# A change to a kernel

A Trainium2 kernel in raw Bass. Each change is traced through the code before it is run; then its result is given, and at the end why.

## The reference

~~~python
import numpy as np
import jax
import jax.numpy as jnp
def _softmax(x, axis=-1):
    return jax.nn.softmax(x, axis=axis)
def _gelu(x):
    return jax.nn.gelu(x, approximate=True)
def _silu(x):
    return jax.nn.silu(x)
def _sigmoid(x):
    return jax.nn.sigmoid(x)
def _layernorm(x, axis=-1, eps=1e-05):
    m = jnp.mean(x, axis=axis, keepdims=True)
    v = jnp.var(x, axis=axis, keepdims=True)
    return (x - m) / jnp.sqrt(v + eps)
def _scatter_add(tgt, idx, src, axis=0):
    return tgt.at[idx].add(src)
def _segment_sum(src, seg, n):
    return jax.ops.segment_sum(src, seg, n)
kernel_name = 'mk_rec_standalone_d1_rec_r8_12985b'
def setup_inputs(seed: int=0):
    np.random.seed(seed)
    _w = jnp.asarray
    def _rec_inputs():
        import jax
        import jax.numpy as jnp
        _rk = jax.random.key(seed)
        r_ids = jax.random.randint(jax.random.fold_in(_rk, 1), (512, 32, 20), 0, 12500, jnp.int32)
        r_lengths = jax.random.randint(jax.random.fold_in(_rk, 2), (512, 32), 0, 21, jnp.int32)
        return (r_ids, r_lengths)
    r_ids, r_lengths = _rec_inputs()
    def _L0_rec_setup():
        import jax, jax.numpy as jnp
        import numpy as np
        B, F, V, L, E = (512, 32, 12500, 20, 64)
        key = jax.random.key(seed)
        k1, k2, k3 = jax.random.split(key, 3)
        ids = jax.random.randint(k1, (B, F, L), 0, V, dtype=jnp.int64)
        lengths = jax.random.randint(k2, (B, F), 0, L + 1, dtype=jnp.int64)
        tables = jax.random.normal(k3, (F, V, E), dtype=jnp.float32) * 0.02
        return {'ids': ids, 'lengths': lengths, 'tables': tables}
    _L0_rec_all = _L0_rec_setup()
    _L0_rec_in = {k: v for k, v in _L0_rec_all.items() if k in ('tables',)}
    del _L0_rec_all
    return {'r_ids': r_ids, 'r_lengths': r_lengths, 'L0_rec_tables': _L0_rec_in['tables']}
def reference(r_ids, r_lengths, L0_rec_tables):
    import jax
    import jax.numpy as jnp
    def _L0_rec_ref(ids, lengths, tables):
        import jax, jax.numpy as jnp
        import numpy as np
        B, F, V, L, E = (512, 32, 12500, 20, 64)
        F_, V_, E_ = tables.shape
        Bq, _, L_ = ids.shape
        flat = tables.reshape(F_ * V_, E_)
        offs = jnp.arange(F_, dtype=ids.dtype)[None, :, None] * V_
        emb = flat[ids + offs]
        mask = (jnp.arange(L_) < lengths[..., None]).astype(emb.dtype)
        pooled = jnp.einsum('bfle,bfl->bfe', emb, mask)
        out = pooled.reshape(Bq, F_ * E_)
        return jnp.nan_to_num(out)
    y = _L0_rec_ref(r_ids, r_lengths, L0_rec_tables)
    return y
_drawn_inputs = setup_inputs
def setup_inputs(seed=0):
    import zlib
    import numpy as np
    out = dict(_drawn_inputs(seed))
    spreads = {}
    factors = {}
    for name, (base, spread) in spreads.items():
        noise = np.random.default_rng([zlib.crc32(name.encode()), seed]).standard_normal(out[name].shape)
        drawn = base * np.exp(spread * noise) if base else spread * noise
        out[name] = jnp.asarray(drawn.astype(out[name].dtype))
    for name, factor in factors.items():
        out[name] = (out[name] * factor).astype(out[name].dtype)
    return out
~~~

## The kernel

This version passes the check below.

~~~python
from contextlib import ExitStack
import concourse.bass as bass
from concourse import mybir
P = 128
M = 18
TRIO = 3
GROUP = 2 * TRIO
SETS = 2
PARTS = 3
CHUNKS = 7
PER_CHUNK = 6
PAIRS = PER_CHUNK // 2
AHEAD = 2
BUFFERS = 8
SLOTS = BUFFERS // 2
PUT_AT = 2
PARTED_AT = {0: 9, 1: 13, 2: 17, 3: 21, 4: 25, 5: 29}
PARTED_BY_VECTOR = {12: 6}
ADDS = (0, 5, 8, 13), (2, 6, 11)
FIRST_ADD = 2, 8
READ_FIRST, READ_SECOND, CLEAN = 1, CHUNKS + 1, CHUNKS + 3
SKIP = 1 << 22
DMA_SCRATCH = 15 * 1024
FMAX = 3.4028234663852886e38
MAGIC = 12582912.0
BYTE_UNIT = 2.0 ** -6
UPPER = 256.0
ALU = mybir.AluOpType
ACT = mybir.ActivationFunctionType
F32 = mybir.dt.float32
F16 = mybir.dt.float16
BF16 = mybir.dt.bfloat16
F8 = mybir.dt.float8e3
I16 = mybir.dt.int16
I32 = mybir.dt.int32
U8 = mybir.dt.uint8
AX_X = mybir.AxisListType.X
def geometry(B, V):
    J = -(-V // P)
    HALF = B // 2
    return J, HALF, 1 + CHUNKS * PER_CHUNK
def build_embedding_bag(nc, ids, lengths, tables, lookup_ids, lookup_lengths, lookup_place, ramps, triangle,
                        out_counted, out_gathered):
    B, F, L = ids.shape
    _, V, E = tables.shape
    J, HALF, GROUPS = geometry(B, V)
    G = F - M
    BLOCKS = B // P
    TILES = BLOCKS * G
    RANKS = TILES * P
    RECORD = L + 1
    WIDE = J * TRIO
    ROOM = -(-WIDE // 4) * 4
    JC = J // CHUNKS
    CE = JC * E
    HALVES = M * 2
    N = HALVES * GROUPS
    P_COLUMNS = GROUPS + 1
    LAST = GROUPS - 1
    EVICTIONS = 1 + CHUNKS * PAIRS
    LAST_BAGS = HALF - LAST * GROUP
    LAST_WORDS = LAST_BAGS // 2
    BODIES = TILES // BUFFERS
    STAGES = 2 * CHUNKS
    assert TILES % BUFFERS == 0 and BUFFERS % 2 == 0 and BODIES > 1
    assert J % CHUNKS == 0 and GROUPS * GROUP >= HALF and PER_CHUNK % 2 == 0 and CHUNKS * PER_CHUNK == LAST
    assert STAGES % AHEAD == 0 and P_COLUMNS % 2 == 0 and L < 32 and LAST_BAGS == 4 and 2 * EVICTIONS % SETS == 0
    assert TRIO * L <= 64 and WIDE <= 512 and HALF == 2 * P and 2 * PARTS * E <= 512
    assert (M - 1) * V + J * P <= F * V and F * V + SKIP < 1 << 24
    table_rows = tables.rearrange("f v e -> (f v) e")
    sorted_records = nc.dram_tensor("sorted_records", (RANKS, RECORD), I32, kind="Internal").ap()
    counted_bags = out_counted.rearrange("(h b) n -> h b n", h=2)
    counted_rows = counted_bags[:, 0:LAST * GROUP].rearrange("h (g x s) n -> g s h x n", x=2, s=TRIO)
    STORES = 2 * TRIO + LAST_WORDS
    added_at = {}
    for f in range(M):
        for stage in ADDS[f % 2]:
            if (f, stage) >= FIRST_ADD and len(added_at) < TILES:
                added_at[f, stage] = len(added_at)
    LEFT = len(added_at)
    with ExitStack() as ctx:
        def sb(name, shape, dt):
            return ctx.enter_context(nc.sbuf_tensor(name, shape, dt))
        def psum(name, shape, dt):
            return ctx.enter_context(nc.psum_tensor(name, shape, dt))
        def sem(name):
            return ctx.enter_context(nc.semaphore(name))
        count_words = [sb(f"counts{h}", [P, J * HALF // 4], I32) for h in range(2)]
        words = [w[:].bitcast(I16).rearrange("p (j w) -> p j w", w=HALF // 2) for w in count_words]
        counts = [w[:].bitcast(F8).rearrange("p (j w x) -> p j w x", w=HALF // 2, x=2) for w in count_words]
        table = sb("table", [P, PARTS, J * E], F32)
        onehot_p = sb("onehot_p", [P, AHEAD, PAIRS + 1, P, 2], BF16)
        onehot_j = sb("onehot_j", [P, AHEAD, PER_CHUNK + 1, ROOM], BF16)
        ramp = sb("ramp", [P, 2 * P + ROOM], F16)
        place = sb("place", [P, 2], F32)
        worth = sb("worth", [P, 2], F16)
        back_a_slot = sb("back_a_slot", [P, 1], F32)
        lane = sb("lane", [P, 1], I32)
        minus_eye = sb("minus_eye", [P, P], BF16)
        p_of = sb("p_of", [P, HALVES, P_COLUMNS], F16)
        j_of = sb("j_of", [P, N], F16)
        pooled = sb("pooled", [P, BLOCKS * E], F32)
        pooled_rows = pooled[:].rearrange("p (h x e) -> p h x e", h=2, x=2)
        row_now = sb("row_now", [P, BUFFERS, RECORD], I32)
        rows = sb("rows", [P, BUFFERS, L * E], F32)
        zeros = sb("zeros", [P, L * E], F32)
        records = sb("records", [P, TILES, RECORD], I32)
        gathered = sb("gathered", [P, BUFFERS * E], F32)
        place_now = sb("place_now", [P, BUFFERS], I32)
        rank = sb("rank", [P, TILES], I32)
        depth = sb("depth", [P, TILES], I32)
        arrival = sb("arrival", [P, TILES], I32)
        is_nan = sb("is_nan", [P, max(BLOCKS, SLOTS) * E], U8)
        FIRST_HALVES = slice(0, 2)
        OTHER_HALVES = slice(2, HALVES)
        def columns(halves):
            return slice(halves.start * GROUPS, halves.stop * GROUPS)
        lookups = rows[:].rearrange("p s n -> p (s n)")
        look_id, look_len = (lookups[:, k * N:(k + 1) * N].bitcast(I32) for k in range(2))
        work_a, work_b = (lookups[:, k * N:(k + 1) * N] for k in range(2, 4))
        scratch = count_words[1][:]
        at = [0]
        def piece(n, dt=I32):
            at[0] += n
            v = scratch[:, at[0] - n:at[0]]
            return v if dt == I32 else v.bitcast(dt)
        id_tile = piece(TILES * L).rearrange("p (k n) -> p k n", k=BLOCKS)
        len_tile = piece(TILES)
        first_row = piece(G * L).rearrange("p (f l) -> p f l", l=L)
        position = piece(G * L).rearrange("p (f l) -> p f l", l=L)
        masked = piece(G * L).rearrange("p (f l) -> p f l", l=L)
        value = piece(L + 1)
        last_rank = piece(TILES)
        length = piece(TILES, F32)
        has = piece((L + 1) * TILES, F32)
        until = piece((L + 1) * TILES, F32)
        before = piece(L + 1, F32)
        shift = piece(L + 1, F32)
        below = piece(L + 1, F32)
        rank_f, depth_f, arrival_f = piece(TILES, F32), piece(TILES, F32), piece(TILES, F32)
        halves = piece(P + L + 1).bitcast(F16)
        tri, has_sum, before_h = halves[:, 0:2 * P], halves[:, 2 * P:2 * P + L + 1], halves[:, 2 * P + L + 1:2 * (P + L + 1)]
        pairs = [psum(f"pairs{s}", [P, 2, 512], F32) for s in range(SETS)]
        rest = psum("rest", [P, 2, 512], F32)
        sums = [psum(f"sums{h}", [P, 512], F32) for h in range(2)]
        ramps_in = sem("ramps_in")
        first_lookups_in = sem("first_lookups_in")
        other_lookups_in = sem("other_lookups_in")
        lookups_read = sem("lookups_read")
        gather_ids_in = sem("gather_ids_in")
        triangle_in = sem("triangle_in")
        iotas_done = sem("iotas_done")
        prepared = sem("prepared")
        zeros_ready = sem("zeros_ready")
        table_in = [sem(f"table_in{c}") for c in range(CHUNKS)]
        rest_done = sem("rest_done")
        eye_ready = sem("eye_ready")
        rest_begun = sem("rest_begun")
        chunk_copied = sem("chunk_copied")
        rest_ready = sem("rest_ready")
        middle_ready = sem("middle_ready")
        low_ready = sem("low_ready")
        low_saved = sem("low_saved")
        parts_ready = sem("parts_ready")
        table_used = sem("table_used")
        onehots_ready = sem("onehots_ready")
        counted = sem("counted")
        counts_saved = sem("counts_saved")
        products_begun = sem("products_begun")
        sums_done = sem("sums_done")
        sums_read = sem("sums_read")
        pooled_scaled = sem("pooled_scaled")
        clean_step = sem("clean_step")
        pooled_ready = sem("pooled_ready")
        pooled_stored = sem("pooled_stored")
        lengths_in = sem("lengths_in")
        length_counts = sem("length_counts")
        ranked = sem("ranked")
        records_ready = sem("records_ready")
        records_out = sem("records_out")
        depths_ready = sem("depths_ready")
        buffer_ready = [sem(f"buffer_ready{k}") for k in range(BUFFERS)]
        rows_in = [sem(f"rows_in{k}") for k in range(BUFFERS)]
        fill_begun = sem("fill_begun")
        added = sem("added")
        gathered_ready = sem("gathered_ready")
        gathered_stored = [sem(f"gathered_stored{x}") for x in range(2)]
        def group(f, h, c, i):
            return f * (2 * GROUPS) + c * PER_CHUNK + (h * GROUPS + i + 1)
        def eviction(f, h, c, q):
            return f * (2 * EVICTIONS) + c * PAIRS + (h * EVICTIONS + q + 1)
        def eviction_at(stage, q):
            return eviction(stage // STAGES, stage // CHUNKS % 2, stage % CHUNKS, q)
        def slot(h, c, q):
            return (h * CHUNKS + c) * PAIRS + q
        by_vector = sorted(PARTED_BY_VECTOR.values())
        begun_in = {u: c for c, u in PARTED_AT.items()}
        PARTED = len(PARTED_AT)
        def parted(f, c):
            return f * PARTED + sorted(PARTED_AT).index(c) + 1
        def halves_of(c):
            return [slice(c * CE + x * CE // 2, c * CE + (x + 1) * CE // 2) for x in range(2)]
        def both_halves(part, c):
            return table[:, part, c * CE:(c + 1) * CE].rearrange("p (x n) -> p x n", x=2)
        def upper_halves(part):
            return table[:, part, :].bitcast(BF16).rearrange("p (n x) -> p n x", x=2)[:, :, 1]
        def lookup_group(c, i):
            return LAST if i < 0 else c * PER_CHUNK + i
        def onehot_set(h, c, i):
            return h % AHEAD if i < 0 else (h * CHUNKS + c) % AHEAD
        def buffer_p(i):
            return (0, 0) if i < 0 else (1 + i // 2, i % 2)
        def pair(h, c, q):
            return pairs[(h * EVICTIONS + c * PAIRS + q + 1) % SETS]
        def sorted_tile(t):
            return TILES - 1 - t // 2 if t % 2 == 0 else t // 2
        def column(t):
            return t % BUFFERS * BODIES + t // BUFFERS
        def known(n, below):
            return isinstance(n, int) and n < below
        block = ctx.enter_context(nc.Block())
        @block.sync
        def _(sp):
            first, other = columns(FIRST_HALVES), columns(OTHER_HALVES)
            sp.dma_start(place[:], lookup_place).then_inc(ramps_in, 16)
            sp.dma_start(look_id[:, first], lookup_ids[:, first]).then_inc(first_lookups_in, 16)
            sp.dma_start(look_len[:, first], lookup_lengths[:, first]).then_inc(first_lookups_in, 16)
            sp.dma_start(ramp[:, 0:2 * P + WIDE], ramps).then_inc(ramps_in, 16)
            def load(f, c):
                src = table_rows[f * V:f * V + J * P, :].rearrange("(p j) e -> p (j e)", j=J)
                sp.dma_start(table[:, 0, c * CE:(c + 1) * CE], src[:, c * CE:(c + 1) * CE]).then_inc(table_in[c], 16)
            def reload(f, c):
                if c < CHUNKS - 1:
                    sp.wait_ge(table_used, (f - 1) * (CHUNKS - 1) + c + 1)
                else:
                    sp.wait_ge(sums_done, 2 * f)
                load(f, c)
            def store(f):
                sp.wait_ge(pooled_ready, f + 1)
                for s in range(TRIO):
                    for h in range(2):
                        sp.dma_start(counted_rows[:, s, h, :, f * E:(f + 1) * E],
                                     pooled_rows[s:LAST * TRIO:TRIO, h]).then_inc(pooled_stored, 16)
                for w, there in enumerate((slice(LAST * GROUP, HALF, 3), slice(LAST * GROUP + 1, HALF - 1))):
                    sp.dma_start(counted_bags[:, there, f * E:(f + 1) * E],
                                 pooled_rows[LAST * TRIO + w:LAST * TRIO + w + 1]).then_inc(pooled_stored, 16)
            def fill_zeros(t):
                sp.dma_start(rows[:, t % BUFFERS, :], zeros[:]).then_inc(buffer_ready[t % BUFFERS], 16)
            def fill_records(t):
                s = sorted_tile(t)
                sp.dma_start(row_now[:, t % BUFFERS, :],
                             sorted_records[s * P:(s + 1) * P, :]).then_inc(buffer_ready[t % BUFFERS], 16)
            def refill(t):
                if t < TILES:
                    sp.wait_ge(added, t - BUFFERS + 1)
                    fill_zeros(t)
                    fill_records(t)
            for c in range(CHUNKS):
                load(0, c)
                if c == 2:
                    sp.dma_start(look_id[:, other], lookup_ids[:, other]).then_inc(other_lookups_in, 16)
                    sp.dma_start(look_len[:, other], lookup_lengths[:, other]).then_inc(other_lookups_in, 16)
            sp.wait_ge(zeros_ready, 1)
            sp.wait_ge(lookups_read, 1)
            for t in range(BUFFERS):
                fill_zeros(t)
            for f in range(1, M):
                for stage in range(STAGES):
                    if (f, stage) in added_at:
                        refill(added_at[f, stage] + BUFFERS)
                    if stage < CHUNKS:
                        reload(f, stage)
                    if (f, stage) == (1, CHUNKS):
                        sp.wait_ge(records_out, 16 * TILES)
                        for t in range(BUFFERS):
                            fill_records(t)
                    if stage == CLEAN + 1:
                        store(f - 1)
            for t in range(LEFT, TILES):
                refill(t + BUFFERS)
            store(M - 1)
            sp.wait_ge(pooled_stored, 16 * STORES * M)
        @block.gpsimd
        def _(pool):
            for out, pattern, base, by in (
                (value, [[1, L + 1]], 0, 0),
                (first_row, [[V, G], [0, L]], M * V, 0),
                (position, [[0, G], [1, L]], 0, 0),
                (records[:, :, L], [[P, TILES]], 0, 1),
                (lane[:], [[1, 1]], 0, 1),
            ) + tuple(
                (last_rank[:, column(k):column(k) + BODIES],
                 [[(sorted_tile(k + BUFFERS) - sorted_tile(k)) * P, BODIES]], sorted_tile(k) * P + P - 1, 0)
                for k in range(BUFFERS)
            ):
                nc.gpsimd.iota(out, pattern=pattern, base=base, channel_multiplier=by).then_inc(iotas_done, 1)
            last_row = pool.to_reg(F * V - 1)
            for k in range(BLOCKS):
                pool.wait_ge(records_ready, k + 1)
                for t in range(k * G, (k + 1) * G):
                    nc.gpsimd.indirect_dma_start(
                        out=sorted_records, out_offset=bass.IndirectOffsetOnAxis(ap=rank[:, t:t + 1], axis=0),
                        in_=records[:, t, :], in_offset=None).then_inc(records_out, 16)
            pool.wait_ge(depths_ready, 1)
            def gather(b, k):
                pool.wait_ge(buffer_ready[k], b * 32 + 32)
                pool.sem_inc(fill_begun, 1)
                n = pool.value_load(depth[0:1, bass.ds(b + column(k), 1)], min_val=1, max_val=L)
                with ExitStack() as deeper:
                    for l in range(L):
                        if l:
                            deeper.enter_context(pool.If(n > l))
                        nc.gpsimd.indirect_dma_start(
                            out=rows[:, k, l * E:(l + 1) * E], out_offset=None, in_=table_rows,
                            in_offset=bass.IndirectOffsetOnAxis(ap=row_now[:, k, l:l + 1], axis=0),
                            bounds_check=last_row, oob_is_err=False).then_inc(rows_in[k], 16)
            def put(b, x):
                pool.wait_ge(gathered_ready, b * 2 + (x + 1))
                pool.sem_inc(fill_begun, 1)
                for k in range(x * SLOTS, (x + 1) * SLOTS):
                    nc.gpsimd.indirect_dma_start(
                        out=out_gathered, out_offset=bass.IndirectOffsetOnAxis(ap=place_now[:, k:k + 1], axis=0),
                        in_=gathered[:, k * E:(k + 1) * E], in_offset=None).then_inc(gathered_stored[x], 16)
            def body(b, first):
                for k in range(BUFFERS):
                    if not first and k % SLOTS == PUT_AT:
                        put(b - 1, k // SLOTS)
                    gather(b, k)
            body(0, True)
            with pool.Fori(1, BODIES) as b:
                body(b, False)
            for x in range(2):
                put(BODIES - 1, x)
                pool.wait_ge(gathered_stored[x], 16 * SLOTS * BODIES)
        @block.scalar
        def _(act):
            act.dma_start(len_tile.rearrange("p (k f) -> p k f", k=BLOCKS),
                          lengths[:, M:F].rearrange("(k p) f -> p k f", p=P)).then_inc(lengths_in, 16)
            act.dma_start(tri, triangle).then_inc(triangle_in, 16)
            act.dma_start(id_tile, ids[:, M:F, :].rearrange("(k p) f l -> p k (f l)", p=P)).then_inc(gather_ids_in, 16)
            def save_counts(f, h, c, q):
                act.wait_ge(counted, eviction(f, h, c, q) + 1)
                if q < 0:
                    dst = words[h][:, :, LAST * TRIO:LAST * TRIO + LAST_WORDS]
                    src = pair(h, c, q)[:, 0, 0:WIDE].rearrange("p (j b) -> p j b", b=TRIO)[:, :, 0:LAST_WORDS]
                else:
                    g = lookup_group(c, 2 * q)
                    dst = words[h][:, :, g * TRIO:(g + 2) * TRIO].rearrange("p j (t b) -> p j t b", t=2)
                    src = pair(h, c, q)[:, :, 0:WIDE].rearrange("p t (j b) -> p j t b", b=TRIO)
                nc.scalar.activation(dst, src, ACT.Copy).then_inc(counts_saved, 1)
            def copy_chunk(f, c):
                if f == 0 and c == min(PARTED_AT):
                    act.wait_ge(rest_begun, 1)
                elif parted(f, c) > 1:
                    act.wait_ge(low_saved, parted(f, c) - 1)
                act.wait_ge(table_in[c], f * 16 + 16)
                nc.scalar.activation(rest[:, :, 0:CE // 2], both_halves(0, c), ACT.Copy).then_inc(chunk_copied, 1)
            def save_middle(f, c):
                act.wait_ge(rest_ready, parted(f, c))
                nc.scalar.activation(both_halves(1, c), rest[:, :, 0:CE // 2], ACT.Copy).then_inc(middle_ready, 1)
            def save_low(f, c):
                act.wait_ge(low_ready, parted(f, c))
                nc.scalar.activation(both_halves(2, c), rest[:, :, 0:CE // 2], ACT.Copy).then_inc(low_saved, 1)
            for f in range(M):
                for h in range(2):
                    save_counts(f, h, 0, -1)
                    for c in range(CHUNKS):
                        for q in range(PAIRS):
                            save_counts(f, h, c, q)
                            u = slot(h, c, q)
                            if u - 2 in begun_in:
                                save_low(f, begun_in[u - 2])
                            if u - 1 in begun_in:
                                save_middle(f, begun_in[u - 1])
                            if u in begun_in:
                                copy_chunk(f, begun_in[u])
        @block.tensor
        def _(pe):
            def count(f, h, c, q):
                n = eviction(f, h, c, q)
                free = n - (SETS - 2 if h == 0 and c == 0 and q < 1 else SETS - 1)
                if not known(free, 1):
                    pe.wait_ge(counts_saved, free)
                for x in range(1 if q < 0 else 2):
                    i = -1 if q < 0 else 2 * q + x
                    pe.wait_ge(onehots_ready, group(f, h, c, i) + 1)
                    s = onehot_set(h, c, i)
                    k, side = buffer_p(i)
                    last = nc.tensor.matmul(pair(h, c, q)[:, x, 0:WIDE], onehot_p[:, s, k, :, side],
                                            onehot_j[:, s, i + 1, 0:WIDE], start=True, stop=True)
                last.then_inc(counted, 1)
            parts = table[:].bitcast(BF16).rearrange("p t (j e x) -> p t j e x", e=E, x=2)
            def multiply(h, j0, j1):
                for j in range(j0, j1):
                    for k in range(HALF // P):
                        last = nc.tensor.matmul(sums[h][:, k * PARTS * E:(k + 1) * PARTS * E],
                                                counts[h][:, j, :, k], parts[:, :, j, :, 1],
                                                start=(j == 0 and k == 0), stop=(j == J - 1), skip_group_check=True)
                if j1 == J:
                    last.then_inc(sums_done, 1)
                elif h == 1 and j1 % JC == 0:
                    last.then_inc(table_used, 1)
            def begin_rest():
                pe.wait_ge(eye_ready, 1)
                pe.wait_ge(ramps_in, 32)
                for x in range(2):
                    last = nc.tensor.matmul(rest[:, x, :], minus_eye[:], ramp[:, 0:512], start=True, stop=True)
                last.then_inc(rest_begun, 1)
            def take_away(part, c, done):
                for x, half in enumerate(halves_of(c)):
                    last = nc.tensor.matmul(rest[:, x, 0:CE // 2], minus_eye[:], upper_halves(part)[:, half],
                                            start=False, stop=True, skip_group_check=True)
                last.then_inc(done, 1)
            def part_table(f, u):
                if u - 2 in begun_in:
                    pe.wait_ge(middle_ready, parted(f, begun_in[u - 2]))
                    take_away(1, begun_in[u - 2], low_ready)
                if u - 1 in begun_in:
                    pe.wait_ge(chunk_copied, parted(f, begun_in[u - 1]))
                    take_away(0, begun_in[u - 1], rest_ready)
            def phase(f, h, with_counts=True, with_products=True):
                if with_counts:
                    count(f, h, 0, -1)
                if with_products:
                    pe.wait_ge(counts_saved, eviction(f, h, 0, -1))
                    free = 2 * f + (h - 1)
                    if not known(free, 1):
                        pe.wait_ge(sums_read, free)
                    pe.sem_inc(products_begun, 1)
                for c in range(CHUNKS):
                    for q in range(PAIRS):
                        if with_counts:
                            count(f, h, c, q)
                        if with_products:
                            if h == 1 and q == 0:
                                if c in PARTED_AT:
                                    pe.wait_ge(low_saved, parted(f, c))
                                else:
                                    pe.wait_ge(parts_ready, f * (CHUNKS - PARTED) + by_vector.index(c) + 1)
                                pe.sem_inc(products_begun, 1)
                            multiply(1 - h, c * JC + q * JC // PAIRS, c * JC + (q + 1) * JC // PAIRS)
                        if with_counts:
                            part_table(f, slot(h, c, q))
            def rank_lengths():
                pe.wait_ge(triangle_in, 16)
                pe.wait_ge(length_counts, 1)
                nc.tensor.matmul(sums[0][:, 0:L + 1], tri[:, 0:P], has_sum, start=True, stop=False)
                nc.tensor.matmul(sums[0][:, 0:L + 1], tri[:, P:2 * P], before_h, start=False, stop=True)
                nc.tensor.matmul(sums[1][:, 0:L + 1], tri[:, P:2 * P], before_h, start=True, stop=True).then_inc(ranked, 1)
            rank_lengths()
            begin_rest()
            phase(0, 0, with_products=False)
            phase(0, 1)
            with pe.Fori(1, M) as f:
                for h in range(2):
                    phase(f, h)
            phase(M, 0, with_counts=False)
        @block.vector
        def _(dve):
            done = [0]
            def step(ins):
                done[0] += 1
                ins.then_inc(prepared, 1)
                dve.wait_ge(prepared, done[0])
            def rows_of_block(k):
                idx = records[:, k * G:(k + 1) * G, 0:L]
                lens = len_tile[:, k * G:(k + 1) * G].unsqueeze(2).to_broadcast([P, G, L])
                if k:
                    dve.wait_ge(records_ready, k)
                nc.vector.tensor_tensor(masked, position, lens, ALU.is_ge)
                step(nc.vector.tensor_tensor(idx, id_tile[:, k, :].rearrange("p (f l) -> p f l", l=L), first_row, ALU.add))
                nc.vector.scalar_tensor_tensor(out=idx, in0=masked, scalar=float(SKIP), in1=idx,
                                               op0=ALU.mult, op1=ALU.add).then_inc(records_ready, 1)
            def by_value(x):
                return x.rearrange("p (v t) -> p v t", t=TILES)
            def over_tiles(x):
                return x.unsqueeze(2).to_broadcast([P, L + 1, TILES])
            def count_lengths():
                step(nc.vector.tensor_scalar(length, len_tile, 0.0, float(L), ALU.max, ALU.min))
                step(nc.vector.tensor_tensor(by_value(has), length.unsqueeze(1).to_broadcast([P, L + 1, TILES]),
                                             over_tiles(value), ALU.is_equal))
                step(nc.vector.tensor_tensor_scan(until, has, has, 0.0, ALU.add, ALU.max))
                ends = by_value(until)[:, :, TILES - 1]
                nc.vector.memset(before[:, 0:1], 0.0)
                step(nc.vector.tensor_copy(before[:, 1:L + 1], ends[:, 0:L]))
                nc.vector.tensor_copy(before_h, before)
                nc.vector.tensor_tensor(has_sum, ends, before, ALU.subtract).then_inc(length_counts, 1)
            def rank_bags():
                dve.wait_ge(ranked, 1)
                step(nc.vector.scalar_tensor_tensor(out=shift, in0=sums[0][:, 0:L + 1], scalar=-1.0, in1=before,
                                                    op0=ALU.add, op1=ALU.subtract))
                nc.vector.tensor_copy(below, sums[1][:, 0:L + 1])
                step(nc.vector.tensor_tensor(by_value(until), by_value(until), over_tiles(shift), ALU.add))
                step(nc.vector.tensor_tensor(until, until, has, ALU.mult))
                step(nc.vector.tensor_reduce(out=rank_f, in_=until.rearrange("p (v t) -> p t v", t=TILES),
                                             axis=AX_X, op=ALU.add))
                nc.vector.tensor_copy(rank[:], rank_f)
            def find_depths():
                fits = has[:, 0:TILES * L].rearrange("p (t l) -> p t l", l=L)
                step(nc.vector.tensor_tensor(fits, below[:, 1:L + 1].unsqueeze(1).to_broadcast([P, TILES, L]),
                                             last_rank.unsqueeze(2).to_broadcast([P, TILES, L]), ALU.is_le))
                step(nc.vector.tensor_reduce(out=depth_f, in_=fits, axis=AX_X, op=ALU.add))
                step(nc.vector.tensor_scalar(depth_f, depth_f, 1.0, None, ALU.max))
                for k in range(BUFFERS):
                    mine = slice(column(k), column(k) + BODIES)
                    nc.vector.tensor_tensor_scan(arrival_f[:, mine], depth_f[:, mine], depth_f[:, mine], 0.0, ALU.add, ALU.max)
                step(nc.vector.tensor_copy(depth[:], depth_f))
                step(nc.vector.tensor_scalar(arrival[:], arrival_f, 16.0, None, ALU.mult))
                dve.sem_inc(depths_ready, 1)
            def columns_of_lookups(halves):
                part = columns(halves)
                a, b = work_a[:, part], work_b[:, part]
                step(nc.vector.tensor_scalar(a, look_id[:, part], 1.0 / J, 0.5 / J - 0.5, ALU.mult, ALU.add))
                step(nc.vector.tensor_scalar(b, a, MAGIC, MAGIC, ALU.add, ALU.subtract))
                nc.vector.tensor_copy(p_of[:, halves, 0:GROUPS], b.rearrange("p (h g) -> p h g", g=GROUPS))
                step(nc.vector.scalar_tensor_tensor(out=a, in0=b, scalar=-float(J), in1=look_id[:, part],
                                                    op0=ALU.mult, op1=ALU.add))
                step(nc.vector.tensor_scalar(b, a, float(TRIO), place[:, 1:2], ALU.mult, ALU.add))
                step(nc.vector.scalar_tensor_tensor(out=j_of[:, part], in0=look_len[:, part], scalar=place[:, 0:1], in1=b,
                                                    op0=ALU.is_gt, op1=ALU.mult))
                last = j_of[:, part].rearrange("p (h g) -> p h g", g=GROUPS)[:, :, LAST]
                step(nc.vector.tensor_scalar(last, last, back_a_slot[:], None, ALU.add))
            def weigh_lookups():
                moved = 2 * L - 0.5
                nc.vector.tensor_scalar(worth[:, 0:1], lane[:], 63.5, UPPER - 1, ALU.is_gt, ALU.mult)
                nc.vector.tensor_scalar(worth[:, 1:2], lane[:], moved, UPPER - 1, ALU.is_gt, ALU.mult)
                step(nc.vector.tensor_scalar(back_a_slot[:], lane[:], moved, None, ALU.is_gt))
                nc.vector.scalar_tensor_tensor(out=back_a_slot[:], in0=lane[:], scalar=63.5, in1=back_a_slot[:],
                                               op0=ALU.is_gt, op1=ALU.subtract)
                step(nc.vector.tensor_scalar(worth[:], worth[:], 1.0, None, ALU.add))
            def negate_eye():
                dve.wait_ge(ramps_in, 32)
                nc.vector.tensor_scalar(minus_eye[:], ramp_twice[:, :, 0], lane[:], -1.0, ALU.is_equal,
                                        ALU.mult).then_inc(eye_ready, 1)
            def prepare(c):
                if c == 0:
                    rank_bags()
                    dve.wait_ge(gather_ids_in, 16)
                if c < BLOCKS:
                    rows_of_block(c)
                elif c == BLOCKS:
                    find_depths()
                elif c == BLOCKS + 1:
                    dve.wait_ge(other_lookups_in, 32)
                    columns_of_lookups(OTHER_HALVES)
                    dve.sem_inc(lookups_read, 1)
            ramp_twice = ramp[:, 0:2 * P].rearrange("p (n x) -> p n x", x=2)
            def single(f, h):
                if f:
                    dve.wait_ge(counted, eviction(f - 1, h, 0, -1) + 1)
                n = (2 * f + h) * GROUPS + LAST
                s = onehot_set(h, 0, -1)
                nc.vector.tensor_scalar(onehot_p[:, s, 0, :, 0], ramp_twice[:, :, 0], p_of[:, 2 * f + h, LAST:LAST + 1], None,
                                        ALU.is_equal)
                nc.vector.tensor_scalar(onehot_j[:, s, 0, :], ramp[:, 2 * P:], j_of[:, n:n + 1], worth[:, 1:2],
                                        ALU.is_equal, ALU.mult).then_inc(onehots_ready, 1)
            def onehots(f, h, c, i):
                n = (2 * f + h) * GROUPS + lookup_group(c, i)
                s = onehot_set(h, c, i)
                if i % 2 == 0:
                    stage = f * STAGES + h * CHUNKS + c
                    if stage >= AHEAD:
                        dve.wait_ge(counted, eviction_at(stage - AHEAD, i // 2) + 1)
                    g = lookup_group(c, i)
                    nc.vector.tensor_tensor(onehot_p[:, s, 1 + i // 2, :, :], ramp_twice,
                                            p_of[:, 2 * f + h, g:g + 2].unsqueeze(1).to_broadcast([P, P, 2]), ALU.is_equal)
                nc.vector.tensor_scalar(onehot_j[:, s, i + 1, :], ramp[:, 2 * P:], j_of[:, n:n + 1], worth[:, 0:1],
                                        ALU.is_equal, ALU.mult).then_inc(onehots_ready, 1)
            cuts = [0]
            def cut_rest(f, c):
                sl = slice(c * CE, (c + 1) * CE)
                dve.wait_ge(table_in[c], f * 16 + 16)
                nc.vector.tensor_tensor(table[:, 1, sl], table[:, 0, sl], upper_halves(0)[:, sl],
                                        ALU.subtract).then_inc(rest_done, 1)
                cuts[0] += 1
            def cut_low(f, c):
                sl = slice(c * CE, (c + 1) * CE)
                dve.wait_ge(rest_done, cuts[0])
                nc.vector.tensor_tensor(table[:, 2, sl], table[:, 1, sl], upper_halves(1)[:, sl],
                                        ALU.subtract).then_inc(parts_ready, 1)
            cleaned = [0]
            def nan_to_num(x):
                w = x.shape[1]
                cleaned[0] += 2
                nc.vector.tensor_tensor(is_nan[:, 0:w], x, x, ALU.not_equal).then_inc(clean_step, 1)
                nc.vector.tensor_scalar(x, x, FMAX, -FMAX, ALU.min, ALU.max).then_inc(clean_step, 1)
                dve.wait_ge(clean_step, cleaned[0])
                return nc.vector.copy_predicated(x, is_nan[:, 0:w], zeros[:, 0:1].to_broadcast([P, w]))
            def read_sums(f, h):
                dve.wait_ge(sums_done, 2 * f + h + 1)
                if h == 0 and f:
                    dve.wait_ge(pooled_stored, f * 16 * STORES)
                nc.vector.tensor_reduce(
                    out=pooled[:, 2 * h * E:2 * (h + 1) * E].rearrange("p (k e) -> p k e", e=E),
                    in_=sums[h][:, 0:2 * PARTS * E].rearrange("p (k t e) -> p k e t", t=PARTS, e=E),
                    axis=AX_X, op=ALU.add).then_inc(sums_read, 1)
            def clean_pooled(f):
                dve.wait_ge(sums_read, 2 * f + 3)
                nc.vector.tensor_scalar(pooled[:], pooled[:], 1.0 / BYTE_UNIT, None, ALU.mult).then_inc(pooled_scaled, 1)
                dve.wait_ge(pooled_scaled, f + 1)
                nan_to_num(pooled[:]).then_inc(pooled_ready, 1)
            def add_rows(t):
                b, k = t // BUFFERS, t % BUFFERS
                if b and k % SLOTS == 0:
                    dve.wait_ge(gathered_stored[k // SLOTS], 16 * SLOTS * b)
                rows_then = dve.value_load(arrival[0:1, column(t):column(t) + 1], min_val=16, max_val=16 * L * BODIES)
                dve.wait_ge(rows_in[k], rows_then)
                nc.vector.tensor_reduce(out=gathered[:, k * E:(k + 1) * E],
                                        in_=rows[:, k, :].rearrange("p (l e) -> p e l", e=E),
                                        axis=AX_X, op=ALU.add)
                nc.vector.tensor_copy(place_now[:, k:k + 1], row_now[:, k, L:L + 1]).then_inc(added, 1)
                if (t + 1) % SLOTS == 0:
                    dve.wait_ge(added, t + 1)
                    x = k // SLOTS
                    nan_to_num(gathered[:, x * SLOTS * E:(x + 1) * SLOTS * E]).then_inc(gathered_ready, 1)
            def chunk(f, h, c):
                stage = h * CHUNKS + c
                if c == 0:
                    single(f, h)
                for i in range(PER_CHUNK):
                    onehots(f, h, c, i)
                    if stage in PARTED_BY_VECTOR and i == 1:
                        cut_rest(f, PARTED_BY_VECTOR[stage])
                    if stage in PARTED_BY_VECTOR and i == 4:
                        cut_low(f, PARTED_BY_VECTOR[stage])
                if f and stage == READ_FIRST:
                    read_sums(f - 1, 0)
                if f and stage == READ_SECOND:
                    read_sums(f - 1, 1)
                if f and stage == CLEAN:
                    clean_pooled(f - 1)
                if (f, stage) in added_at:
                    add_rows(added_at[f, stage])
            nc.vector.memset(ramp[:, 2 * P + WIDE:], 0.0)
            nc.vector.memset(zeros[:], 0.0).then_inc(zeros_ready, 1)
            dve.sem_inc(sums_read, 1)
            dve.wait_ge(iotas_done, 5 + BUFFERS)
            weigh_lookups()
            dve.wait_ge(lengths_in, 16)
            count_lengths()
            negate_eye()
            dve.wait_ge(first_lookups_in, 32)
            columns_of_lookups(FIRST_HALVES)
            for f in range(M):
                for h in range(2):
                    for c in range(CHUNKS):
                        chunk(f, h, c)
                        if f == 0 and h == 0:
                            prepare(c)
            for t in range(LEFT, TILES):
                add_rows(t)
            for h in range(2):
                read_sums(M - 1, h)
            clean_pooled(M - 1)
def kernel(r_ids, r_lengths, L0_rec_tables):
    import numpy as np
    import concourse.bacc as bacc
    from concourse.bass_utils import run_bass_kernel_spmd
    ids, lengths, tables = (np.ascontiguousarray(a) for a in (r_ids, r_lengths, L0_rec_tables))
    B, F, L = ids.shape
    _, V, E = tables.shape
    J, HALF, GROUPS = geometry(B, V)
    TILES = B // P * (F - M)
    def by_group(a):
        padded = np.zeros((2, GROUPS * GROUP, M, L), a.dtype)
        padded[:, :HALF] = a.reshape(2, HALF, M, L)
        there = np.zeros((2, 64, M, 2, GROUPS), a.dtype)
        there[:, :TRIO * L] = padded.reshape(2, GROUPS, 2, TRIO, M, L).transpose(2, 3, 5, 4, 0, 1).reshape(
            2, TRIO * L, M, 2, GROUPS)
        return there.reshape(P, M * 2 * GROUPS)
    place = np.zeros((2, 64, 2), np.float32)
    place[:, :, 0] = 1 << 20
    place[:, :TRIO * L, 0] = np.arange(TRIO * L) % L
    place[:, :TRIO * L, 1] = 1 + np.arange(TRIO * L) // L
    ramps = np.concatenate([np.arange(2 * P) // 2, 1 + np.arange(J * TRIO)]).astype(np.float16)
    arrays = {
        "ids": ids,
        "lengths": lengths,
        "tables": tables,
        "lookup_ids": by_group(ids[:, :M]),
        "lookup_lengths": by_group(np.broadcast_to(lengths[:, :M, None], (B, M, L))),
        "lookup_place": place.reshape(P, 2),
        "ramps": np.tile(ramps, (P, 1)),
        "triangle": np.concatenate([np.triu(np.ones((P, P)), 1), np.ones((P, P))], axis=1).astype(np.float16),
    }
    nc = bacc.Bacc("TRN2", target_bir_lowering=False, num_devices=1, dynamic_dma_scratch_size=DMA_SCRATCH)
    args = [nc.dram_tensor(n, a.shape, mybir.dt.from_np(a.dtype), kind="ExternalInput").ap()
            for n, a in arrays.items()]
    args.append(nc.dram_tensor("out_counted", (B, M * E), F32, kind="ExternalOutput").ap())
    args.append(nc.dram_tensor("out_gathered", (TILES * P, E), F32, kind="ExternalOutput").ap())
    build_embedding_bag(nc, *args)
    got = run_bass_kernel_spmd(nc, [arrays], core_ids=[0]).results[0]
    tiles = got["out_gathered"].reshape(B // P, F - M, P, E).transpose(0, 2, 1, 3).reshape(B, (F - M) * E)
    return np.concatenate([got["out_counted"], tiles], axis=1)
~~~

## The check

Each version is built for the chip and then run in the instruction-level simulator with its race detector on. The run must end, and the outputs must be finite and agree with the reference within bounds. A version can fail by a data race, a semaphore race, a deadlock, NaN or inf, wrong values, a read of memory that it has not written, or a refusal by the build. The simulator fills memory that was never written with NaN and refuses most reads of bytes that still belong to an earlier tile.

## Change 1, to the kernel above

~~~diff
--- before.py
+++ after.py
@@ -14,6 +14,8 @@
 BUFFERS = 8
 SLOTS = BUFFERS // 2
 PUT_AT = 2
+def turn(l):
+    return (l + 1) // 2 % 2
 PARTED_AT = {0: 9, 1: 13, 2: 17, 3: 21, 4: 25, 5: 29}
 PARTED_BY_VECTOR = {12: 6}
 ADDS = (0, 5, 8, 13), (2, 6, 11)
@@ -65,7 +67,7 @@
     assert TILES % BUFFERS == 0 and BUFFERS % 2 == 0 and BODIES > 1
     assert J % CHUNKS == 0 and GROUPS * GROUP >= HALF and PER_CHUNK % 2 == 0 and CHUNKS * PER_CHUNK == LAST
     assert STAGES % AHEAD == 0 and P_COLUMNS % 2 == 0 and L < 32 and LAST_BAGS == 4 and 2 * EVICTIONS % SETS == 0
-    assert TRIO * L <= 64 and WIDE <= 512 and HALF == 2 * P and 2 * PARTS * E <= 512
+    assert L % 4 == 0 and TRIO * L <= 64 and WIDE <= 512 and HALF == 2 * P and 2 * PARTS * E <= 512
     assert (M - 1) * V + J * P <= F * V and F * V + SKIP < 1 << 24
     table_rows = tables.rearrange("f v e -> (f v) e")
     sorted_records = nc.dram_tensor("sorted_records", (RANKS, RECORD), I32, kind="Internal").ap()
@@ -109,7 +111,7 @@
         place_now = sb("place_now", [P, BUFFERS], I32)
         rank = sb("rank", [P, TILES], I32)
         depth = sb("depth", [P, TILES], I32)
-        arrival = sb("arrival", [P, TILES], I32)
+        arrived, arrival = (sb(name, [P, 2, TILES], I32) for name in ("arrived", "arrival"))
         is_nan = sb("is_nan", [P, max(BLOCKS, SLOTS) * E], U8)
         FIRST_HALVES = slice(0, 2)
         OTHER_HALVES = slice(2, HALVES)
@@ -137,7 +139,9 @@
         before = piece(L + 1, F32)
         shift = piece(L + 1, F32)
         below = piece(L + 1, F32)
-        rank_f, depth_f, arrival_f = piece(TILES, F32), piece(TILES, F32), piece(TILES, F32)
+        rank_f, depth_f = piece(TILES, F32), piece(TILES, F32)
+        runs_f = until[:, 4 * TILES:(4 + L // 4) * TILES].rearrange("p (t q) -> p t q", t=TILES)
+        turn_f, arrival_f = (until[:, 2 * x * TILES:2 * (x + 1) * TILES].rearrange("p (x t) -> p x t", x=2) for x in range(2))
         halves = piece(P + L + 1).bitcast(F16)
         tri, has_sum, before_h = halves[:, 0:2 * P], halves[:, 2 * P:2 * P + L + 1], halves[:, 2 * P + L + 1:2 * (P + L + 1)]
         pairs = [psum(f"pairs{s}", [P, 2, 512], F32) for s in range(SETS)]
@@ -179,8 +183,9 @@
         records_ready = sem("records_ready")
         records_out = sem("records_out")
         depths_ready = sem("depths_ready")
+        scanned = sem("scanned")
         buffer_ready = [sem(f"buffer_ready{k}") for k in range(BUFFERS)]
-        rows_in = [sem(f"rows_in{k}") for k in range(BUFFERS)]
+        rows_in = [[sem(f"rows_in{k}_{x}") for x in range(2)] for k in range(BUFFERS)]
         fill_begun = sem("fill_begun")
         added = sem("added")
         gathered_ready = sem("gathered_ready")
@@ -305,15 +310,21 @@
             def gather(b, k):
                 pool.wait_ge(buffer_ready[k], b * 32 + 32)
                 pool.sem_inc(fill_begun, 1)
-                n = pool.value_load(depth[0:1, bass.ds(b + column(k), 1)], min_val=1, max_val=L)
+                n = pool.value_load(depth[0:1, bass.ds(b + column(k), 1)], min_val=2, max_val=L)
+                landed = [pool.value_load(arrived[0:1, x, bass.ds(b + column(k), 1)], min_val=0, max_val=16 * L * BODIES)
+                          for x in range(2)]
                 with ExitStack() as deeper:
                     for l in range(L):
-                        if l:
+                        if l > 1:
                             deeper.enter_context(pool.If(n > l))
+                        x = turn(l)
+                        if l % 2 and l > 1:
+                            pool.wait_ge(rows_in[k][x], landed[x] + 16 * sum(turn(i) == x for i in range(l)))
+                            pool.sem_inc(fill_begun, 1)
                         nc.gpsimd.indirect_dma_start(
                             out=rows[:, k, l * E:(l + 1) * E], out_offset=None, in_=table_rows,
                             in_offset=bass.IndirectOffsetOnAxis(ap=row_now[:, k, l:l + 1], axis=0),
-                            bounds_check=last_row, oob_is_err=False).then_inc(rows_in[k], 16)
+                            bounds_check=last_row, oob_is_err=False).then_inc(rows_in[k][x], 16)
             def put(b, x):
                 pool.wait_ge(gathered_ready, b * 2 + (x + 1))
                 pool.sem_inc(fill_begun, 1)
@@ -500,11 +511,21 @@
                 step(nc.vector.tensor_tensor(fits, below[:, 1:L + 1].unsqueeze(1).to_broadcast([P, TILES, L]),
                                              last_rank.unsqueeze(2).to_broadcast([P, TILES, L]), ALU.is_le))
                 step(nc.vector.tensor_reduce(out=depth_f, in_=fits, axis=AX_X, op=ALU.add))
-                step(nc.vector.tensor_scalar(depth_f, depth_f, 1.0, None, ALU.max))
+                step(nc.vector.tensor_reduce(out=runs_f, in_=fits.rearrange("p t (q x) -> p t q x", x=4)[:, :, :, 1:3],
+                                             axis=AX_X, op=ALU.add))
+                step(nc.vector.tensor_reduce(out=turn_f[:, 1, :], in_=runs_f, axis=AX_X, op=ALU.add))
+                step(nc.vector.tensor_scalar(depth_f, depth_f, 2.0, None, ALU.max))
+                step(nc.vector.tensor_scalar(turn_f[:, 1, :], turn_f[:, 1, :], 1.0, None, ALU.max))
+                step(nc.vector.tensor_copy(depth[:], depth_f))
+                step(nc.vector.tensor_tensor(turn_f[:, 0, :], depth_f, turn_f[:, 1, :], ALU.subtract))
                 for k in range(BUFFERS):
                     mine = slice(column(k), column(k) + BODIES)
-                    nc.vector.tensor_tensor_scan(arrival_f[:, mine], depth_f[:, mine], depth_f[:, mine], 0.0, ALU.add, ALU.max)
-                step(nc.vector.tensor_copy(depth[:], depth_f))
+                    for x in range(2):
+                        nc.vector.tensor_tensor_scan(arrival_f[:, x, mine], turn_f[:, x, mine], turn_f[:, x, mine], 0.0,
+                                                     ALU.add, ALU.max).then_inc(scanned, 1)
+                dve.wait_ge(scanned, 2 * BUFFERS)
+                step(nc.vector.tensor_tensor(turn_f, arrival_f, turn_f, ALU.subtract))
+                step(nc.vector.tensor_scalar(arrived[:], turn_f, 16.0, None, ALU.mult))
                 step(nc.vector.tensor_scalar(arrival[:], arrival_f, 16.0, None, ALU.mult))
                 dve.sem_inc(depths_ready, 1)
             def columns_of_lookups(halves):
@@ -603,8 +624,10 @@
                 b, k = t // BUFFERS, t % BUFFERS
                 if b and k % SLOTS == 0:
                     dve.wait_ge(gathered_stored[k // SLOTS], 16 * SLOTS * b)
-                rows_then = dve.value_load(arrival[0:1, column(t):column(t) + 1], min_val=16, max_val=16 * L * BODIES)
-                dve.wait_ge(rows_in[k], rows_then)
+                rows_then = [dve.value_load(arrival[0:1, x, column(t):column(t) + 1], min_val=16, max_val=16 * L * BODIES)
+                             for x in range(2)]
+                for x in range(2):
+                    dve.wait_ge(rows_in[k][x], rows_then[x])
                 nc.vector.tensor_reduce(out=gathered[:, k * E:(k + 1) * E],
                                         in_=rows[:, k, :].rearrange("p (l e) -> p e l", e=E),
                                         axis=AX_X, op=ALU.add)
~~~

### Trace

1. The hunks in order.
 - `turn(l)` is a new Python function.
 - The assert gains `L % 4 == 0`.
 - `arrival` becomes `[P, 2, TILES]` and `arrived` is added with that shape.
 - `arrival_f` loses its own piece. `runs_f`, `turn_f` and `arrival_f` become views of `until`.
 - Semaphore `scanned` is new, and `rows_in[k]` becomes a pair.
 - `gather` loads `landed`, issues l=0 and l=1 unconditionally, and waits before each odd l>1.
 - `find_depths` computes counts per turn, inclusive scans, and exclusive scans into `arrived`.
 - `add_rows` waits on both semaphores of a buffer.

2. Constants: L=20, V=12500, J=98, BLOCKS=4, G=14, TILES=56, BUFFERS=8, BODIES=7. `L % 4 == 0` holds. `turn` gives 0,1,1,0,0,1,1,0,0,... so turn 1 is l%4 in {1,2} and turn 0 is l%4 in {0,3}. Over 20 rows each turn has 10.

3. Does the DVE count match what Pool issues? `fits[t,l]` is `below[l+1] <= last_rank`, true exactly while l is below the tile's depth. `rearrange("p t (q x) -> p t q x", x=4)[:, :, :, 1:3]` picks l%4 in {1,2}, so `turn_f[:, 1]` is the turn 1 count.
 - Depth 0 or 1: count 0, raised to 1; depth raised to 2; turn 0 is 2-1=1. Pool issues l=0 (turn 0) and l=1 (turn 1). They match.
 - Depth 4: l=1,2 give 2, turn 0 is 2 (l=0,3). They match.
 - Depth 7: l=1,2,5,6 give 4, turn 0 is 3 (l=0,3,4). They match.
 - Depth 20: 10 and 10.

4. Does the unconditional l=1 add a wrong row when the depth is 1 or 0? Each `row_now[:, k, 1]` comes from `masked*SKIP + idx`, since position 1 >= length. The index is past `last_row`, and `oob_is_err=False` skips it, so the zeros from `fill_zeros` stay. This is the treatment l=0 had for an empty bag. It closes.

5. Views of `until` (21*56=1176 words). `turn_f` is 0:112, `arrival_f` 112:224 and `runs_f` 4*56=224 to 9*56=504, that is 280 = 56*5. They are disjoint. Is `until` still live? Its last reader is the `rank_f` reduction in `rank_bags`, wrapped in `step`, run in `prepare(0)`; `find_depths` runs in `prepare(4)`. `fits` lies in `has`, a separate piece, whose last reader `until*has` was also stepped. The scratch now uses 56 words less, so it still fits in 6272 words.

6. Same-engine order matters, because the Trainium skill's VectorE page says the DRAIN does not make a read-after-write safe. Each dependent pair is checked: `fits` stepped, then `depth_f` and `runs_f`; `runs_f` stepped, then its reduction; the maxima stepped; `depth` copy stepped; `turn_f[:, 0, :]` stepped before the scans. The 16 scans carry `scanned`, and `dve.wait_ge(scanned, 2 * BUFFERS)` wants exactly 8*2=16. The in-place `arrival_f - turn_f` is stepped before `arrived`, and `arrived` and `arrival` are stepped before `dve.sem_inc(depths_ready, 1)`. All closed.

7. Scan values: state = max(state + d, d) with d >= 1, a running sum. It covers `column(k)` to +7, whose columns are k*7+b, and `column(t)` is k*7+b. `arrival` is inclusive and `arrived` exclusive, both times 16, exact in fp32. For depths 20,18 in buffer 0 and turn 0: counts 10 and 9, `arrived` 0,160, `arrival` 160,304. For b=6 the maximum is 70*16=1120, below `max_val` 2240. The minimum of `arrival` is 16, matching `min_val=16`; `arrived` starts at 0, matching 0. Depth has minimum 2, matching `min_val=2`.

8. Operand forms: the reduction input is [P,56,5,2], a partition dim and three free dims, as `read_sums` already reduces from four dims. Its output is [P,56,5]. The second goes [P,56,5] to [P,56]. `turn_f`, `arrival_f` and `arrived` are all [P,2,56]. All is fp32 SBUF except the int32 outputs, which are written as the `arrival` output was. No refusal appears.

9. Pool waits, first trip b=0,k=0, n=20, landed=(0,0).
 - l=0 increments semaphore 0; l=1,2 increment semaphore 1.
 - l=3: x=0, one earlier turn 0 entry, so the wait is 16. Then 3 and 4 go to semaphore 0.
 - l=5: x=1, entries 1,2, wait 32.
 - l=7: x=0, entries 0,3,4, wait 48.
 - l=19: x=0, entries 0,3,4,7,8,11,12,15,16, wait 144, then l=19 brings 160.

 Can later increments stand in for earlier ones? The DMA page warns that two DMAs in flight on one semaphore can fill each other's count. At each wait everything issued on that semaphore is exactly the amount awaited, so only the full landing meets it. No ambiguity.

10. Middle trip b=1 with earlier counts (10,10): landed is 160 and 160, and the wait at l=3 is 176. Are the preceding increments all in? `buffer_ready[k]` at 64 needs the refill, which follows `added >= t-BUFFERS+1`, which follows DVE waits for 160 on both semaphores. They are. The last trip b=6 follows the same chain. A shallow tile skips the nested waits together with their DMAs, since the `If` encloses both.

11. DVE wait: both registers are loaded, then both waits follow, then the reduction. Final value per semaphore is the inclusive sum; nothing increments further before `added`, because refill depends on it. Reads of `rows[:, k]` follow both turns, so all l are covered. Is any other user of the old `rows_in[k]` left? The printed uses are `gather` and `add_rows`; both are indexed `[k][x]`.

12. Deadlock: does a new Pool wait depend on anything but earlier DMAs from the same queue? The waited gathers need only `row_now` and `rows`, both ready after `buffer_ready`. The wait is before the next issue, never before its own source. DVE and sync dependencies are unchanged. `fill_begun` now rises more often, but nothing waits on it.

13. Pool registers: three loads per gather, plus sums such as `landed[x] + 16*c`. Loads lie outside the `If`s and the sums are made inside them. Each pair (x,c) is used once within a gather, so no value from a skipped branch is reused outside. The kernel is built on `bacc`, which allocates registers; DVE already makes 56 loads. How many Pool registers remain free is not printed.
 The value loads read `arrived` on partition 0, equal on all partitions since `below` comes from the all-ones triangle half. They come after `pool.wait_ge(depths_ready, 1)`.

14. Space: growth is 2*448-224=672 B. Tensors: 50176 counts, 75264 table, 4096+8288 onehots, 40960 rows, 5120 zeros, 4704 records and about 13000 of the rest give about 201.6 KB. The limit is 229376-15360=214016 B, so over 12 KB is left. Semaphores rise by 9 to about 72.

15. Hazard of the scratch being overwritten by counts: ScalarE writes `words[1]` only after `counted` of the second half, which needs one-hots issued by DVE after `prepare(6)`. The added work in `prepare(4)` is complete by then through `step`.

16. No fault was found. The riskiest access is the staged wait inside `gather`, whose value must equal what was issued on that semaphore; `sum(turn(i) == x for i in range(l))` with the exclusive `arrived` closes it, and the clamps to 2 and 1 match the unconditional pair. What remains is builder behaviour with register-valued waits inside nested `If`s. The forecast is a pass.

Verdict before the run: it passes the check (chance of passing: 87 in 100).

### Result

The version passed the check. It also gave the right result on a Trainium2 chip.

## Why change 1 passed

A near version failed with a data race:

~~~text
RaceCondition: Single-core race (core 0)
READ(counts1) without proper synchronization with prior op WRITE(counts1) which is DVE instruction #91, but this READ is only synchronized with DVE instructions through #90.
Prior Instruction I-7733 : DVE TensorScalarPtr wait:S[prepared]>=23 out=[dt.float32@counts1_set+4676:[[6272, 128], [1, 7]]] in=[dt.float32@counts1_set+4620:[[6272, 128], [1, 7]], 0, dt.float32@counts1_set+4620:[[6272, 128], [1, 7]]] op0=AluOpType.add reverse0=False op1=AluOpType.max reverse1=False apply_transpose=False is_tensor_scalar_addr=False is_scalar_tensor_tensor=True is_tensor_tensor_scan=True negate_second_output=False 
[cut]
~~~

From that version to this one (the hunks that bear on the fault; 6 others are left out):

~~~diff
--- before.py
+++ after.py
@@ -182,6 +184,7 @@
         records_out = sem("records_out")
         depths_ready = sem("depths_ready")
+        scanned = sem("scanned")
         buffer_ready = [sem(f"buffer_ready{k}") for k in range(BUFFERS)]
-        rows_in = [sem(f"rows_in{k}") for k in range(BUFFERS)]
+        rows_in = [[sem(f"rows_in{k}_{x}") for x in range(2)] for k in range(BUFFERS)]
         fill_begun = sem("fill_begun")
         added = sem("added")
@@ -506,11 +512,19 @@
                                              last_rank.unsqueeze(2).to_broadcast([P, TILES, L]), ALU.is_le))
                 step(nc.vector.tensor_reduce(out=depth_f, in_=fits, axis=AX_X, op=ALU.add))
-                step(nc.vector.tensor_scalar(depth_f, depth_f, 1.0, None, ALU.max))
+                step(nc.vector.tensor_reduce(out=runs_f, in_=fits.rearrange("p t (q x) -> p t q x", x=4)[:, :, :, 1:3],
+                                             axis=AX_X, op=ALU.add))
+                step(nc.vector.tensor_reduce(out=turn_f[:, 1, :], in_=runs_f, axis=AX_X, op=ALU.add))
+                step(nc.vector.tensor_scalar(depth_f, depth_f, 2.0, None, ALU.max))
+                step(nc.vector.tensor_scalar(turn_f[:, 1, :], turn_f[:, 1, :], 1.0, None, ALU.max))
+                step(nc.vector.tensor_copy(depth[:], depth_f))
+                step(nc.vector.tensor_tensor(turn_f[:, 0, :], depth_f, turn_f[:, 1, :], ALU.subtract))
                 for k in range(BUFFERS):
                     mine = slice(column(k), column(k) + BODIES)
-                    nc.vector.tensor_tensor_scan(arrival_f[:, mine], depth_f[:, mine], depth_f[:, mine], 0.0, ALU.add, ALU.max)
-                step(nc.vector.tensor_tensor(arrived_f, arrival_f, depth_f, ALU.subtract))
-                step(nc.vector.tensor_copy(depth[:], depth_f))
-                step(nc.vector.tensor_scalar(arrived[:], arrived_f, 16.0, None, ALU.mult))
+                    for x in range(2):
+                        nc.vector.tensor_tensor_scan(arrival_f[:, x, mine], turn_f[:, x, mine], turn_f[:, x, mine], 0.0,
+                                                     ALU.add, ALU.max).then_inc(scanned, 1)
+                dve.wait_ge(scanned, 2 * BUFFERS)
+                step(nc.vector.tensor_tensor(turn_f, arrival_f, turn_f, ALU.subtract))
+                step(nc.vector.tensor_scalar(arrived[:], turn_f, 16.0, None, ALU.mult))
                 step(nc.vector.tensor_scalar(arrival[:], arrival_f, 16.0, None, ALU.mult))
                 dve.sem_inc(depths_ready, 1)
~~~

The result could most easily have broken between the scans that fill `arrival_f` and the first instruction that reads them.

In the near version eight scans carried no increment. The next instruction, `step(nc.vector.tensor_tensor(arrived_f, arrival_f, depth_f, ALU.subtract))`, read their output with no wait after them. The message names the write as I-7733, DVE instruction #91, at offset 4676. Counting the `piece` calls puts `arrival_f` at 4676 and `depth_f` at 4620, so this is the scan of k=0. The reader is not named; that subtraction is the likely one, synchronized only through #90.

The version before change 1 had the same bare scans. There `step(nc.vector.tensor_copy(depth[:], depth_f))` stood between them and the read of `arrival_f`. The copy did not touch `arrival_f`, and its wait covered the earlier DVE work.

Change 1 moves that copy ahead of the scans. In its place each of the 16 scans gets `.then_inc(scanned, 1)`, and `dve.wait_ge(scanned, 2 * BUFFERS)` waits for all 16 before `arrival_f` is read.

The deciding rule comes from the message, and the Trainium skill's VectorE page agrees: the DRAIN does not make a same-engine read-after-write safe.

The gather waits also hold. Each asks for exactly what has been issued on its semaphore so far.

The trace in hindsight. The forecast was right. Step 6 decided it: it lists the scans and closes them with `dve.wait_ge(scanned, 2 * BUFFERS)` at 8*2=16, the place where the near version raced. Step 9 closes the other risk, shared completion counts on `rows_in`. Step 13 left open how many Pool registers remain, and step 16 left open register-valued waits inside nested `If`s. The pass settles both for this build. The chip result given shows the right output there too.

To carry over. When a change adds or moves a reader of a result whose producers carry no increment, or moves away the waited instruction that stood between them, check that a wait after the last producer still covers every one of them, even on the same VectorE queue.
